# A change to a kernel

A Trainium2 kernel in raw Bass. Each change is traced through the code before it is run; then its result is given, and at the end why.

## The inputs

From the reference program:

~~~python
kernel_name = 'mk_gnn_preln_d2_gnn_r32_8db48f'
~~~

The reference program's inputs, by name, type and shape:

~~~text
x: float32 [625, 512]
src: int32 [10000]
dst: int32 [10000]
edge_type_3: int32 [10000]
node_type_3: int32 [625]
L0_gnn_W_rel: float32 [3, 512, 512]
L0_gnn_b_rel: float32 [3, 512]
L0_gnn_W_self: float32 [3, 512, 512]
L0_gnn_b_self: float32 [3, 512]
L1_gnn_W_qkv: float32 [1536, 512]
L1_gnn_b_qkv: float32 [1536]
L1_gnn_W_ff: float32 [512, 512]
L1_gnn_b_ff: float32 [512]
~~~

## The kernel

This version passes the check below. Parts that the changes do not touch are left out, as marked.

~~~python
from contextlib import ExitStack
import concourse.bass as bass
from concourse import mybir
F32 = mybir.dt.float32
F32R = mybir.dt.float32r
F16 = mybir.dt.float16
F8 = mybir.dt.float8e4
I32 = mybir.dt.int32
ALU = mybir.AluOpType
ACT = mybir.ActivationFunctionType
AX = mybir.AxisListType
P = 128
BIG = 1.0e30
EPS = 1e-5
EXACT16 = 2048
def gnn_kernel(nc, x_d, src_d, dst_d, etype_d, ntype_d, wrel_d, brel_d, wself_d, bself_d,
               wqkv_d, bqkv_d, wff_d, bff_d, out_d):
    N, D = x_d.shape
    E = src_d.shape[0]
    R = wrel_d.shape[0]
    T = wself_d.shape[0]
    DK = 64
    H = D // DK
    KD = D // P
    NT = -(-N // P)
    NP = NT * P
    LAST = N - (NT - 1) * P
    EL = 125
    EC = E // EL
    WIN = 32
    NW = NP // WIN
    G = 6
    HALF = NP // 2
    NWT = R + T
    SCALE = float(DK) ** -0.5
    NS, NPR = 3, 6
    assert (N, D, E, R, T) == (625, 512, 10000, 3, 3) and EC * EL == E
    with ExitStack() as ctx:
        def sb(name, shape, dt):
            return ctx.enter_context(nc.sbuf_tensor(name, shape, dt))
        def sem(name):
            return ctx.enter_context(nc.semaphore(name))
# ... lines 43 to 48 left out
        ybuf = sb("ybuf", [P, 2, D], F32)
        edges_i = sb("edges_i", [EC, 3, EL], I32)
        edge_keys = sb("edge_keys", [P, 2, 96], F32)
        ntype_i = sb("ntype_i", [NT, P], I32)
# ... lines 53 to 58 left out
        bqk = sb("bqk", [P, 2 * KD], F32)
        chunk_mm = sb("chunk_mm", [EC, 2], F32)
        win_iota = sb("win_iota", [NW, 2], F32)
        c_iota = sb("c_iota", [NW, 2, EC], F32)
        cover = sb("cover", [NW, 3, EC], F32)
        win_c = sb("win_c", [NW, 4], F32)
        bounds = sb("bounds", [1, 3, 32], I32)
        bounds_f = sb("bounds_f", [1, 4, 32], F32)
        stats = sb("stats", [P, NT, 6], F32)
# ... lines 68 to 77 left out
        Z_BYTES = 2 * KD * NP * 4
        W_BYTES = 2 * KD * D * 4
        RAW_BYTES = KD * D * 4
        ctx.enter_context(nc.sbuf_tensor("arena", [P, 167936 // 4], F32))
        arena0 = nc.sbuf_base - 167936
        at_byte = {}
        def place(name, offset, shape, dt):
            t = nc.alloc_sbuf_tensor_at(name, shape, dt, offset=arena0 + offset)
            return t
        o_z1, o_z0 = 0, Z_BYTES
# ... lines 88 to 90 left out
        o_ss = o_r4 + 4 * 4 * D * 2 * 4
        hT = place("hT", o_z1, [P, 2, KD, NP], F32R)
        zT = [place("zT_even", o_z0, [P, 2, KD, NP], F32R), place("zT_odd", o_z1, [P, 2, KD, NP], F32R)]
        h2T = place("h2T", o_z1, [P, 2, KD, NP], F32R)
# ... lines 95 to 102 left out
        mcount = place("mcount", o_r4 + 39040, [P, 2, 512], F32)
        edges_f = place("edges_f", o_r4 + 60544, [EC, 2, EL], F32)
        mlog = place("mlog", o_r4 + 43136, [P, 2, 512], F32)
        self_sum = place("self_sum", o_ss, [P, NT, D], F32)
# ... lines 107 to 120 left out
        banks = ctx.enter_context(nc.psum_tensor("banks", [P, 8, 512], F32))
# ... lines 122 to 133 left out
        s_win = sem("s_win")
        s_adj = sem("s_adj")
        s_res = sem("s_res")
        s_var = sem("s_var")
        s_norm0 = sem("s_norm0")
# ... lines 139 to 152 left out
        s_mask = sem("s_mask")
        s_qk = sem("s_qk")
        s_kcp = sem("s_kcp")
        s_kcl = sem("s_kcl")
        s_sc = sem("s_sc")
        s_smax = sem("s_smax")
        s_exp = sem("s_exp")
        s_tr = sem("s_tr")
        s_pta = sem("s_pta")
        s_ptd = sem("s_ptd")
        s_pv = sem("s_pv")
        s_norm = sem("s_norm")
        s_rb = sem("s_rb")
        s_rsb = sem("s_rsb")
        s_msg = sem("s_msg")
        s_mhi = sem("s_mhi")
        s_mlo = sem("s_mlo")
        s_ff = sem("s_ff")
        s_xb = sem("s_xb")
        s_x1 = sem("s_x1")
        s_fin = sem("s_fin")
        s_out = [sem("s_out0"), sem("s_out1")]
        side = {w: [] for w in range(NW)}
        side[1] = [("hT", 0, 0), ("hT", 1, 0)]
        side[2] = [("hT", 2, 0), ("hT", 3, 0)]
        side[3] = [("hT", 4, 0), ("self", 0, 0)]
        for n in range(1, T * NT):
            side[3 + n].append(("self", n // NT, n % NT))
        def z_units(r):
            return [("z", r, dt, half) for dt in range(KD) for half in range(2)]
        schedule = [("cnt", half, 0) for half in range(2)] + z_units(0) + z_units(1)
        for it in range(NT):
            schedule += [("gemm", 0, it), ("m", it, 0), ("m", it, 1)]
        schedule += z_units(2)
        wt_units = [("wt", g, kt) for g in range(3) for kt in range(KD)]
        for it in range(NT):
            schedule += [("gemm", 1, it)] + wt_units[3 * it:3 * it + 3]
        schedule += [("wt", 3, 0), ("wt", 3, 1)]
        for it in range(NT):
            schedule.append(("gemm", 2, it))
            if it >= 2:
                schedule.append(("h2T", it - 2, 0))
            schedule.append(("ln", it))
            if it == 0:
                schedule += [("wt", 3, 2), ("wt", 3, 3)]
        schedule += [("v", 0, 0), ("v", 1, 0), ("h2T", 3, 0), ("v", 2, 0), ("h2T", 4, 0), ("v", 3, 0), ("v", 4, 0)]
        schedule += [("k", a, half) for a in range(KD) for half in range(2)]
        schedule += [("q", a, half) for a in range(KD) for half in range(2)]
        ring = [u for w in range(NW) for u in side[w]] + [u for u in schedule if u[0] not in ("gemm", "ln")]
        number = {u: n for n, u in enumerate(ring)}
        def bank(u):
            return banks[:, 5 + number[u] % 3, :]
        def used_weights(eng, q):
            if q < T:
                eng.wait_ge(s_unit, number[("self", q, NT - 1)] + 1)
            else:
                eng.wait_ge(s_gemm, q - T + 1)
        act_units = [u for u in ring if u[0] in ("hT", "z", "wt", "h2T", "q", "k")]
        act_done = {u: n + 1 for n, u in enumerate(act_units)}
        m_units = [u for u in ring if u[0] == "m"]
        def m_cols(part):
            return (0, 4 * P) if part == 0 else (4 * P, P)
        attention = []
        LAG = 3
        for m in range(NT * H + 8):
            if m < NT * H:
                attention += [("score", m), ("smax", m)]
            if 0 <= m - LAG < NT * H:
                attention.append(("turn", m - LAG))
                attention += [("fill", f) for f in range(NT * NT * H // 4) if (4 * f + 3) // NT == m - LAG]
            if m < NT * H:
                attention.append(("exp", m))
            if m >= 10 and (m - 10) % H == 0 and (m - 10) // H < NT:
                attention.append(("norm", (m - 10) // H))
            if m >= 11 and (m - 11) % H == 0 and (m - 11) // H < NT:
                attention.append(("rb", (m - 11) // H))
            if m >= LAG + 3 and (m - LAG - 3) % 2 == 0 and (m - LAG - 3) // 2 < NT * KD:
                attention.append(("pv", (m - LAG - 3) // 2))
            if m >= LAG + 10 and (m - LAG - 10) % H == 0:
                attention.append(("msg", (m - LAG - 10) // H))
            if m >= LAG + 11 and (m - LAG - 11) % H == 0:
                attention += [("ff", (m - LAG - 11) // H), ("out", (m - LAG - 11) // H)]
        WINDOW_CHUNKS, BOUNDS, EDGE_KEYS, MASKS, BIASES = 6, 9, 10, 14, 16
# ... lines 236 to 265 left out
        def _(pool):
# ... lines 267 to 271 left out
                                    pattern=[[-1, P]], channel_multiplier=1).then_inc(s_fill, 1)
            nc.gpsimd.iota(win_iota[:], [[WIN, 2]], base=0, channel_multiplier=WIN,
                           allow_small_or_imprecise_dtypes=True).then_inc(s_fill, 1)
            nc.gpsimd.iota(c_iota[:, 0, :], [[1, EC]], base=1, channel_multiplier=0,
                           allow_small_or_imprecise_dtypes=True).then_inc(s_fill, 1)
            nc.gpsimd.iota(c_iota[:, 1, :], [[-1, EC]], base=EC, channel_multiplier=0,
                           allow_small_or_imprecise_dtypes=True).then_inc(s_fill, 1)
            nc.gpsimd.memset(edge_keys[:], -1.0).then_inc(s_fill, 1)
            nc.gpsimd.iota(iota[:], [[1, R * NP]], base=0, channel_multiplier=0,
                           allow_small_or_imprecise_dtypes=True).then_inc(s_fill, 1)
            pool.wait_ge(s_fill, 4)
            nc.gpsimd.tensor_copy(ident16[:], ident[:]).then_inc(s_fill, 1)
            nc.gpsimd.memset(sel6[:], 0.0).then_inc(s_fill, 1)
            nc.gpsimd.memset(mask6[:], 0.0).then_inc(s_fill, 1)
            nc.gpsimd.memset(eps_c[:], EPS).then_inc(s_fill, 1)
            pool.wait_ge(s_fill, 11)
            for r in range(R):
                nc.gpsimd.memset(sel6[:, r, r:r + 1], 1.0).then_inc(s_fill, 1)
            def weights_lo(q, kt):
                pool.wait_ge(s_whi, q + 1)
                nc.gpsimd.tensor_tensor(w_hl[q % 2][:, 1, kt], raw[q % 2][:, kt],
                                        w_hl[q % 2][:, 0, kt].bitcast(F32), ALU.subtract).then_inc(s_wlo, 1)
            pieces = {0: [(0, 0), (0, 1)], 1: [(0, 2), (0, 3)]}
            for q, w0 in ((1, 4), (2, 9), (3, 14)):
                for kt in range(KD):
                    pieces[w0 + kt] = [(q, kt)]
            for w in range(NW):
                for q, kt in pieces.get(w, []):
                    weights_lo(q, kt)
                if 10 <= w < 10 + NT:
                    it = w - 10
                    pool.wait_ge(s_h16hi, it + 1)
                    nc.gpsimd.tensor_tensor(h16[:, 1, it, :], in0[:, it, :], h16[:, 0, it, :], ALU.subtract
                                            ).then_inc(s_h16lo, 1)
            for kt in range(KD):
                weights_lo(4, kt)
            for n, u in enumerate(m_units):
                _, it, part = u
                c0, cn = m_cols(part)
                pool.wait_ge(s_ln, n + 1)
                pool.wait_ge(s_ufree, number[u] + 1)
                nc.gpsimd.tensor_tensor(mask_add[:, it, c0:c0 + cn], mask_add[:, it, c0:c0 + cn],
                                        mlog[:, n % 2, 0:cn], ALU.subtract).then_inc(s_mask, 1)
            for kt in range(KD):
                weights_lo(5, kt)
            for it in range(NT):
                pool.wait_ge(s_bias, 80)
                pool.wait_ge(s_y, it + 1)
                nc.gpsimd.tensor_tensor(xs[:, it, :], xs[:, it, :], bff_rows[:], ALU.add).then_inc(s_xb, 1)
            pool.wait_ge(s_xb, NT)
            for a in range(KD):
                pool.wait_ge(s_qk, 4 * (a + 1))
                for hh in range(2):
                    me, other = 64 * hh, 64 - 64 * hh
# ... lines 326 to 336 left out
        def _(act):
# ... lines 338 to 347 left out
            def weights_hi(q):
                act.wait_ge(s_raw[q % 2], 16 * (q // 2 + 1))
                if q >= 2:
                    used_weights(act, q - 2)
                nc.scalar.activation(w_hl[q % 2][:, 0], raw[q % 2][:], ACT.Copy).then_inc(s_whi, 1)
            def standard_deviation(layer, t0, t1, count):
                act.wait_ge(s_var, count)
                nc.scalar.activation(rstd[:, layer, t0:t1, 0], mv[:, layer, t0:t1, 1], ACT.Sqrt,
                                     bias=eps_c[:]).then_inc(s_std, 1)
            def store_window(w):
                act.wait_ge(s_win, w + 1)
                nc.scalar.activation(adjT[:, :, :, w * WIN:(w + 1) * WIN],
                                     banks[:, w % 2, 0:NT * R * WIN].rearrange("p (t r i) -> p t r i", t=NT, r=R),
                                     ACT.Copy).then_inc(s_adj, 1)
            act.wait_ge(s_fill, 16)
            nc.scalar.activation(warm[:, 0:1], eps_c[:], ACT.Sqrt)
# ... lines 364 to 366 left out
            def rows0(it):
                nc.scalar.activation(in0[:, it, :], xs[:, it, :], ACT.Relu, bias=shift0[:, it:it + 1],
                                     scale=rstd[:, 0, it, 1:2]).then_inc(s_y0, 1)
            def h16_hi(it):
                act.wait_ge(s_y0, it + 1)
                nc.scalar.activation(h16[:, 0, it, :], in0[:, it, :], ACT.Copy).then_inc(s_h16hi, 1)
            for it in range(NT):
                rows0(it)
            def unit_part(u):
                kind = u[0]
                if kind not in ("hT", "z", "wt", "h2T", "q", "k"):
                    return
                act.wait_ge(s_unit, number[u] + 1)
                if kind == "hT":
                    it = u[1]
                    ins = nc.scalar.activation(hT[:, 0, :, it * P:(it + 1) * P],
                                               bank(u).rearrange("p (k i) -> p k i", k=KD), ACT.Copy)
                elif kind == "h2T":
                    it = u[1]
                    ins = nc.scalar.activation(h2T[:, 0, :, it * P:(it + 1) * P],
                                               bank(u).rearrange("p (k i) -> p k i", k=KD), ACT.Relu)
                elif kind == "z":
                    _, r, dt, half = u
                    if u == ("z", 0, 0, 0):
                        act.wait_ge(s_h16lo, NT)
                    ins = nc.scalar.activation(zT[r % 2][:, 0, dt, half * HALF:(half + 1) * HALF],
                                               bank(u)[:, 0:HALF], ACT.Copy)
                elif kind == "wt":
                    _, g, kt = u
                    if u == ("wt", 0, 0):
                        act.wait_ge(s_mask, len(m_units))
                    to = wqkvT[:, 0, kt, g * D:(g + 1) * D] if g < 3 else wffT[:, 0, kt, :]
                    ins = nc.scalar.activation(to, bank(u), ACT.Copy)
                else:
                    _, a, half = u
                    n = a if kind == "k" else KD + a
                    if n == 0:
                        act.wait_ge(s_keys, BIASES)
                    if n >= 2:
                        act.wait_ge(s_qk, 4 * (n - 1))
                    ins = nc.scalar.activation(qk_f[:, n % 2, half * HALF:(half + 1) * HALF], bank(u)[:, 0:HALF],
                                               ACT.Identity, bias=bqk[:, n:n + 1],
                                               scale=-SCALE if kind == "q" else 1.0)
                ins.then_inc(s_uhi, 1)
            w_at = {4: 1, 9: 2, 14: 3, 19: 4}
            for w in range(NW):
                if w >= 1:
                    for u in side[w - 1]:
                        unit_part(u)
                store_window(w)
                if w in w_at:
                    weights_hi(w_at[w])
                if 10 <= w < 10 + NT:
                    h16_hi(w - 10)
            n_ln = 0
            for u in schedule:
                if u == ("z", 2, 0, 0):
                    weights_hi(5)
                if u[0] == "m":
                    cn = m_cols(u[2])[1]
                    act.wait_ge(s_mc, n_ln + 1)
                    if n_ln >= 2:
                        act.wait_ge(s_mask, n_ln - 1)
                    nc.scalar.activation(mlog[:, n_ln % 2, 0:cn], mcount[:, n_ln % 2, 0:cn], ACT.Ln
                                         ).then_inc(s_ln, 1)
                    n_ln += 1
                    continue
                if u[0] == "ln":
                    standard_deviation(1, u[1], u[1] + 1, 2 + u[1])
                    if u[1] == NT - 1:
                        nc.scalar.activation(warm[:, 1:2], eps_c[:], ACT.Exp)
                    continue
                if u[0] == "gemm":
                    continue
                unit_part(u)
                if u[0] == "k" and u[2] == 1:
                    a = u[1]
# ... lines 444 to 478 left out
        def _(dve):
            links = [0]
            def chain(ins):
                links[0] += 1
                ins.then_inc(s_chain, 1)
                dve.wait_ge(s_chain, links[0])
# ... lines 485 to 492 left out
            def statistics(layer, it):
                chain(nc.vector.bn_stats(stats[:, it, :], xs[:, it, :]))
                return nc.vector.bn_aggr(mv[:, layer, it, :], stats[:, it, :])
            def normalise(layer, it, to):
                nc.vector.tensor_scalar(to, xs[:, it, :], mv[:, layer, it, 0:1], rstd[:, layer, it, 1:2],
                                        ALU.subtract, ALU.mult).then_inc(s_y, 1)
            dve.wait_ge(s_fill, 8)
            dve.wait_ge(s_prep, 1)
            low = banks[0:NW, 2, 0:EC]
            high = banks[0:NW, 2, EC:2 * EC]
            chain(nc.vector.tensor_scalar(cover[:, 0, :], low, win_iota[:, 1:2], None, ALU.is_lt))
            chain(nc.vector.scalar_tensor_tensor(out=cover[:, 1, :], in0=high, scalar=win_iota[:, 0:1],
# ... lines 505 to 507 left out
            chain(nc.vector.tensor_tensor_reduce(cover[:, 2, :], cover[:, 1, :], c_iota[:, 1, :], 1.0, 0.0,
                                                 ALU.mult, ALU.max, win_c[:, 0:1]))
            chain(nc.vector.tensor_scalar(win_c[:, 0:1], win_c[:, 0:1], -1.0, float(EC), ALU.mult, ALU.add))
            nc.vector.tensor_scalar(win_c[:, 2:3], win_c[:, 0:1], float(EC - 1), None, ALU.min
                                    ).then_inc(s_keys, 1)
            dve.wait_ge(s_x, 32)
            statistics(0, 0)
            dve.wait_ge(s_prep, 2)
            brow = banks[0:1, 3, 0:2 * NW]
            chain(nc.vector.tensor_copy(bounds_f[:, 0:2, 0:NW], brow.rearrange("p (b w) -> p b w", b=2)))
            chain(nc.vector.scalar_tensor_tensor(out=bounds_f[:, 2, 0:NW], in0=bounds_f[:, 0, 0:NW], scalar=1.0,
                                                 in1=bounds_f[:, 1, 0:NW], op0=ALU.add, op1=ALU.max))
            chain(nc.vector.tensor_tensor(bounds_f[:, 3, 0:NW], bounds_f[:, 2, 0:NW], bounds_f[:, 0, 0:NW],
                                          ALU.subtract))
            chain(nc.vector.tensor_reduce(bounds_f[:, 3, 31:32], bounds_f[:, 3, 0:NW], AX.X, ALU.max))
            nc.vector.tensor_copy(bounds[:, 0, 0:NW], bounds_f[:, 0, 0:NW]).then_inc(s_keys, 1)
            nc.vector.tensor_copy(bounds[:, 1, 0:NW], bounds_f[:, 2, 0:NW]).then_inc(s_keys, 1)
            nc.vector.tensor_copy(bounds[:, 2, 0:1], bounds_f[:, 3, 31:32]).then_inc(s_keys, 1)
            dve.wait_ge(s_prep, 3)
            nc.vector.tensor_copy(edge_keys[0:EL, :, 0:EC], banks[0:EL, 4, 0:2 * EC].rearrange("p (k c) -> p k c", k=2)
                                  ).then_inc(s_keys, 1)
            for it in range(1, NT):
                ins = nc.vector.bn_stats(stats[:, it, :], xs[:, it, :])
            links[0] += 1
            ins.then_inc(s_chain, 1)
            dve.wait_ge(s_keys, BOUNDS)
            lo = load_bounds(dve, nc, bounds, 0, NW, EC)
            hi = load_bounds(dve, nc, bounds, 1, NW, EC)
            widest = dve.value_load(bounds[0:1, 2, 0:1], min_val=1, max_val=EC)
            asked = [dve.alloc_register(name=f"asked_dve_{i}") for i in range(2)]
            for par in range(2):
                dve.reg_mov(asked[par], G // 2)
            dve.wait_ge(s_chain, links[0])
            for it in range(1, NT):
                ins = nc.vector.bn_aggr(mv[:, 0, it, :], stats[:, it, :])
            ins.then_inc(s_var, 1)
            def masks():
                for t in range(T):
                    nc.vector.tensor_scalar(type_mask[:, :, t], banks[:, 4, 160:160 + NT], float(t), None,
                                            ALU.is_equal).then_inc(s_keys, 1)
                dve.wait_ge(s_fill, 16)
                dve.wait_ge(s_keys, MASKS - 1)
                nc.vector.tensor_copy(mask6[:, :, R:R + T], type_mask[:]).then_inc(s_keys, 1)
            def biases():
                dve.wait_ge(s_prep, 4)
                nc.vector.tensor_copy(bqk[:, 0:KD], banks[:, 2, 176 + KD:176 + 2 * KD]).then_inc(s_keys, 1)
                nc.vector.tensor_scalar(bqk[:, KD:2 * KD], banks[:, 2, 176:176 + KD], -SCALE, None, ALU.mult
                                        ).then_inc(s_keys, 1)
            def factors0():
                dve.wait_ge(s_std, 1)
                chain(nc.vector.reciprocal(rstd[:, 0, :, 1], rstd[:, 0, :, 0]))
                nc.vector.scalar_tensor_tensor(out=shift0[:], in0=mv[:, 0, :, 0], scalar=-1.0, in1=rstd[:, 0, :, 1],
                                               op0=ALU.mult, op1=ALU.mult).then_inc(s_norm0, 1)
            def hot_group(w, c):
                par = w % 2
                for k in range(G):
                    if k % (G // 2) == 0:
                        dve.wait_ge(s_slot[par], dve.snap(asked[par], min_val=1, max_val=1 << 20))
                        dve.reg_add(asked[par], asked[par], G // 2)
                        g, n = slice(k, k + G // 2), G // 2
                        nc.vector.tensor_tensor(
                            dst_hot[:, par, g].rearrange("p g (r i) -> p g r i", r=R),
                            iota[:, :, w * WIN:(w + 1) * WIN].unsqueeze(1).broadcast_to([P, n, R, WIN]),
                            edge_keys[:, 1, bass.ds(c + k, n)].unsqueeze(2).unsqueeze(3)
                            .broadcast_to([P, n, R, WIN]), ALU.is_equal).then_inc(s_dst[par], n)
                    nc.vector.tensor_scalar(src_hot[:, par, k, :], iota[:, 0, :],
                                            edge_keys[:, 0, bass.ds(c + k, 1)], None, ALU.is_equal
                                            ).then_inc(s_src[par], 1)
            def further_groups(w):
                with dve.If(hi[w] > lo[w] + G):
                    with dve.Fori(lo[w] + G, hi[w], G) as c:
                        hot_group(w, c)
            def residual(w):
                dve.wait_ge(s_adj, w + 1)
                with dve.If(widest > EXACT16 // EL):
                    nc.vector.tensor_tensor(
                        adjT_res[:, :, :, w * WIN:(w + 1) * WIN],
                        banks[:, w % 2, 0:NT * R * WIN].rearrange("p (t r i) -> p t r i", t=NT, r=R),
                        adjT[:, :, :, w * WIN:(w + 1) * WIN], ALU.subtract, saturate=False)
                nc.vector.engine_nop().then_inc(s_res, 1)
            def unit_part(u):
                kind = u[0]
                b = bank(u)
                dve.wait_ge(s_unit, number[u] + 1)
                if u in act_done:
                    dve.wait_ge(s_uhi, act_done[u])
                if kind in ("hT", "h2T"):
                    it = u[1]
                    to = hT if kind == "hT" else h2T
                    nc.vector.scalar_tensor_tensor(
                        out=to[:, 1, :, it * P:(it + 1) * P], in0=b.rearrange("p (k i) -> p k i", k=KD), scalar=0.0,
                        in1=to[:, 0, :, it * P:(it + 1) * P].bitcast(F32), op0=ALU.max, op1=ALU.subtract
                    ).then_inc(s_ufree, 1)
                elif kind == "self":
                    _, t, it = u
                    m = type_mask[:, it, t:t + 1]
                    if t == 0:
                        nc.vector.tensor_scalar(self_sum[:, it, :], b, m, None, ALU.mult).then_inc(s_ufree, 1)
                    else:
                        dve.wait_ge(s_ufree, number[("self", t - 1, it)] + 1)
                        nc.vector.scalar_tensor_tensor(out=self_sum[:, it, :], in0=b, scalar=m,
                                                       in1=self_sum[:, it, :], op0=ALU.mult, op1=ALU.add
                                                       ).then_inc(s_ufree, 1)
                elif kind == "cnt":
                    half = u[1]
                    nc.vector.tensor_copy(cnt6[:, half * HALF:(half + 1) * HALF], b[0:R + T, 0:HALF]
                                          ).then_inc(s_ufree, 1)
                elif kind == "z":
                    _, r, dt, half = u
                    cols = slice(half * HALF, (half + 1) * HALF)
                    nc.vector.tensor_tensor(zT[r % 2][:, 1, dt, cols], b[:, 0:HALF],
                                            zT[r % 2][:, 0, dt, cols].bitcast(F32), ALU.subtract
                                            ).then_inc(s_ufree, 1)
                elif kind == "wt":
                    _, g, kt = u
                    to = (lambda part: wqkvT[:, part, kt, g * D:(g + 1) * D]) if g < 3 else \
                         (lambda part: wffT[:, part, kt, :])
                    nc.vector.tensor_tensor(to(1), b, to(0).bitcast(F32), ALU.subtract).then_inc(s_ufree, 1)
                elif kind == "m":
                    _, it, part = u
                    n = m_units.index(u)
                    c0, cn = m_cols(part)
                    if n >= 2:
                        dve.wait_ge(s_ln, n - 1)
                    nc.vector.tensor_scalar(mcount[:, n % 2, 0:cn], b[:, 0:cn], 1.0, None, ALU.max
                                            ).then_inc(s_mc, 1)
                    nc.vector.tensor_scalar(mask_add[:, it, c0:c0 + cn], b[:, 0:cn], 0.0, BIG,
                                            ALU.is_equal, ALU.mult).then_inc(s_ufree, 1)
                elif kind == "v":
                    jt = u[1]
                    dve.wait_ge(s_bias, 80)
                    nc.vector.tensor_tensor(v_sb[:, jt, :], b, bv_rows[:], ALU.add).then_inc(s_ufree, 1)
                elif kind == "q":
                    nc.vector.engine_nop().then_inc(s_ufree, 1)
                    if u[2] == 1:
                        split_q(u[1])
                else:
                    nc.vector.engine_nop().then_inc(s_ufree, 1)
                    if u[2] == 1:
                        split_k(u[1])
            def split_q(a):
                f = qk_f[:, (KD + a) % 2, :]
                for hh in range(2):
                    me = 64 * hh
                    nc.vector.tensor_copy(q_st[me:me + 64, 2 * a + hh, :], f[me:me + 64]).then_inc(s_qk, 1)
                for hh in range(2):
                    me, other = 64 * hh, 64 - 64 * hh
                    dve.wait_ge(s_qk, 4 * (KD + a) + hh + 1)
                    nc.vector.tensor_tensor(q_st[other:other + 64, 2 * a + hh, :], f[me:me + 64],
                                            q_st[me:me + 64, 2 * a + hh, :].bitcast(F32), ALU.subtract
                                            ).then_inc(s_qk, 1)
            def split_k(a):
                f = qk_f[:, a % 2, :]
                for hh in range(2):
                    me = 64 * hh
                    nc.vector.tensor_copy(k_hi[me:me + 64, 2 * a + hh, :], f[me:me + 64]).then_inc(s_qk, 1)
                for hh in range(2):
                    me = 64 * hh
                    dve.wait_ge(s_qk, 4 * a + hh + 1)
                    nc.vector.tensor_tensor(k_lo[me:me + 64, 2 * a + hh, :], f[me:me + 64],
                                            k_hi[me:me + 64, 2 * a + hh, :].bitcast(F32), ALU.subtract
                                            ).then_inc(s_qk, 1)
            dve.wait_ge(s_keys, EDGE_KEYS)
            dve.wait_ge(s_fill, 9)
            hot_group(0, lo[0])
            factors0()
            hot_group(1, lo[1])
            masks()
            for w in range(NW):
                further_groups(w)
                if w + 2 < NW:
                    hot_group(w + 2, lo[w + 2])
                if w == 2:
                    biases()
                residual(w)
                for u in side[w]:
                    unit_part(u)
            for u in schedule:
                if u[0] == "ln":
                    it = u[1]
                    dve.wait_ge(s_acc, it + 1)
                    chain(nc.vector.tensor_tensor(self_sum[:, it, :], banks[:, it, :], self_sum[:, it, :],
                                                  ALU.add))
                    chain(nc.vector.scalar_tensor_tensor(out=xs[:, it, :], in0=self_sum[:, it, :], scalar=0.0,
                                                         in1=xs[:, it, :], op0=ALU.max, op1=ALU.add))
                    statistics(1, it).then_inc(s_var, 1)
                    dve.wait_ge(s_std, 2 + it)
                    chain(nc.vector.reciprocal(rstd[:, 1, it, 1:2], rstd[:, 1, it, 0:1]))
                    if it >= 2:
                        dve.wait_ge(s_unit, number[("h2T", it - 2, 0)] + 1)
                    normalise(1, it, ybuf[:, it % 2, :])
                elif u[0] != "gemm":
                    unit_part(u)
            for step in attention:
                kind, n = step
# ... lines 703 to 743 left out
        def _(pe):
            mm = nc.tensor.matmul
            PASSES = ((0, 0), (0, 1), (1, 0))
            pe.wait_ge(s_fill, 4)
            pe.wait_ge(s_keys, 2)
            for k in range(2):
                ins = mm(banks[0:NW, 2, k * EC:(k + 1) * EC], chunk_mm[:, k:k + 1].broadcast_to([EC, NW]),
                         ident[0:EC, 0:EC], start=(k == 0), stop=True, skip_group_check=True)
            ins.then_inc(s_prep, 1)
            pe.wait_ge(s_keys, WINDOW_CHUNKS)
            for k, col in enumerate((2, 1)):
                ins = mm(banks[0:1, 3, k * NW:(k + 1) * NW], win_c[:, col:col + 1], ident[0:NW, 0:NW],
                         start=(k == 0), stop=True, skip_group_check=True)
            ins.then_inc(s_prep, 1)
            for k in range(2):
                nc.tensor.transpose(banks[0:EL, 4, k * EC:(k + 1) * EC], edges_f[:, k, :], ident[0:EC, 0:EC])
            nc.tensor.transpose(banks[:, 4, 160:160 + NT], ntype_f[:], ident[0:NT, 0:NT]).then_inc(s_prep, 1)
            pe.wait_ge(s_keys, BOUNDS)
            pe.wait_ge(s_fill, 16)
            lo = load_bounds(pe, nc, bounds, 0, NW, EC)
            hi = load_bounds(pe, nc, bounds, 1, NW, EC)
            widest = pe.value_load(bounds[0:1, 2, 0:1], min_val=1, max_val=EC)
            filled = [pe.alloc_register(name=f"filled_pe_{i}") for i in range(2)]
            for par in range(2):
                pe.sem_inc(s_slot[par], G)
                pe.reg_mov(filled[par], G // 2)
            def turn(w, first):
                par = w % 2
                for k in range(G):
                    if k % (G // 2) == 0:
                        count = pe.snap(filled[par], min_val=1, max_val=1 << 20)
                        pe.wait_ge(s_src[par], count)
                        pe.wait_ge(s_dst[par], count)
                        pe.reg_add(filled[par], filled[par], G // 2)
                    for jt in range(NT):
                        ins = mm(banks[:, w % 2, jt * R * WIN:(jt + 1) * R * WIN],
                                 src_hot[:, par, k, jt * P:(jt + 1) * P], dst_hot[:, par, k, :],
                                 start=(first and k == 0 and jt == 0), stop=True, skip_group_check=True)
                    ins.then_inc(s_slot[par], 1)
            def window(w):
                if w >= 2:
                    pe.wait_ge(s_res, w - 1)
                turn(w, True)
                with pe.If(hi[w] > lo[w] + G):
                    with pe.Fori(lo[w] + G, hi[w], G):
                        turn(w, False)
                mm(banks[:, w % 2, 500:501], ident16[:], ident16[:, 0:1], start=False, stop=True,
                   skip_group_check=True).then_inc(s_win, 1)
            def take_bank(u):
                if number[u] >= 3:
                    pe.wait_ge(s_ufree, number[u] - 2)
            def unit(u):
                kind = u[0]
                take_bank(u)
                b = bank(u)
                if kind in ("hT", "h2T"):
                    it = u[1]
                    if kind == "hT":
                        pe.wait_ge(s_y0, it + 1)
                        rows = in0[:, it, :]
                    else:
                        pe.wait_ge(s_y, it + 1)
                        rows = ybuf[:, it % 2, :]
                    for kt in range(KD):
                        ins = nc.tensor.transpose(b[:, kt * P:(kt + 1) * P], rows[:, kt * P:(kt + 1) * P], ident[:])
                elif kind == "self":
                    _, t, it = u
                    if it == 0:
                        pe.wait_ge(s_wlo, KD * (t + 1))
                    if t == 0:
                        pe.wait_ge(s_ufree, number[("hT", it, 0)] + 1)
                    ins = gemm(b, hT, it, w_hl[t % 2], 0, D)
                elif kind == "cnt":
                    half = u[1]
                    cols = slice(half * HALF, (half + 1) * HALF)
                    if half == 0:
                        pe.wait_ge(s_adj, NW)
                        pe.wait_ge(s_res, NW)
                        pe.wait_ge(s_keys, MASKS)
                        pe.wait_ge(s_fill, 16)
                    for it in range(NT):
                        a, z = max(it * P, half * HALF), min((it + 1) * P, (half + 1) * HALF)
                        if a < z:
                            mm(b[0:R + T, a - half * HALF:z - half * HALF], mask6[:, it, :],
                               ident16[:, a - it * P:z - it * P], start=(a == half * HALF), stop=False,
                               skip_group_check=True)
                    with pe.If(widest > EXACT16 // EL):
                        for r in range(R):
                            for jt in range(NT):
                                mm(b[0:R + T, 0:HALF], sel6[:, r, :], adjT_res[:, jt, r, cols], start=False,
                                   stop=False, skip_group_check=True)
                    for r in range(R):
                        for jt in range(NT):
                            ins = mm(b[0:R + T, 0:HALF], sel6[:, r, :], adjT[:, jt, r, cols], start=False,
                                     stop=(r == R - 1 and jt == NT - 1), skip_group_check=True)
                elif kind == "z":
                    _, r, dt, half = u
                    cols = slice(half * HALF, (half + 1) * HALF)
                    if (r, dt, half) == (0, 0, 0):
                        pe.wait_ge(s_h16lo, NT)
                    feats = slice(dt * P, (dt + 1) * P)
                    pairs = [(p, jt) for jt in range(NT) for p in range(2)]
                    def add(adj, pick, start, stop):
                        for n, (p, jt) in enumerate(pick):
                            ins = mm(b[:, 0:HALF], h16[:, p, jt, feats], adj[:, jt, r, cols],
                                     start=(start and n == 0), stop=(stop and n == len(pick) - 1),
                                     skip_group_check=True)
                        return ins
                    add(adjT, pairs[:-1], True, False)
                    with pe.If(widest > EXACT16 // EL):
                        add(adjT_res, pairs, False, False)
                    ins = add(adjT, pairs[-1:], False, True)
                elif kind == "m":
                    _, it, part = u
                    tiles = range(4) if part == 0 else range(4, NT)
                    items = [(r, jt) for jt in tiles for r in range(R)]
                    def add(adj, pick, start, stop):
                        for n, (r, jt) in enumerate(pick):
                            rows = (jt - tiles[0]) * P
                            ins = mm(b[:, rows:rows + P], adj[:, jt, r, it * P:(it + 1) * P], ident16[:],
                                     start=(start and n == 0), stop=(stop and n == len(pick) - 1),
                                     skip_group_check=True)
                        return ins
                    add(adjT, items[:-1], True, False)
                    with pe.If(widest > EXACT16 // EL):
                        add(adjT_res, items, False, False)
                    ins = add(adjT, items[-1:], False, True)
# ... lines 871 to 877 left out
                elif kind in ("q", "k"):
                    _, a, half = u
                    o = (0 if kind == "q" else D) + a * P
                    if u == ("k", 0, 0):
                        pe.wait_ge(s_ufree, number[("h2T", NT - 1, 0)] + 1)
                    n = 0
                    for kt in range(KD):
                        for pw, ph in PASSES:
                            ins = mm(b[:, 0:HALF], wqkvT[:, pw, kt, o:o + P],
                                     h2T[:, ph, kt, half * HALF:(half + 1) * HALF],
                                     start=(n == 0), stop=(n == 3 * KD - 1))
                            n += 1
# ... lines 890 to 893 left out
            def gemm(to, lhs, it, weights, c0, cn, start=True):
                n = 0
                for kt in range(KD):
                    for pl, pw in PASSES:
                        ins = mm(to, lhs[:, pl, kt, it * P:(it + 1) * P], weights[:, pw, kt, c0:c0 + cn],
                                 start=(start and n == 0), stop=(n == 3 * KD - 1), skip_group_check=True)
                        n += 1
                return ins
            for w in range(NW):
                window(w)
                for u in side[w]:
                    unit(u)
                if w == 1:
                    pe.wait_ge(s_bias, 80)
                    nc.tensor.transpose(banks[:, 2, 176:176 + 3 * KD], bqkv_r[:], ident[0:3 * KD, 0:3 * KD]
                                        ).then_inc(s_prep, 1)
            for u in schedule:
                if u[0] == "ln":
                    continue
# ... lines 913 to 927 left out
            for step in attention:
                kind, n = step
                if kind == "score":
# ... lines 931 to 936 left out
                    if n >= 2:
                        pe.wait_ge(s_smax, n - 1)
                    for half in range(2):
                        cols = slice(half * HALF, (half + 1) * HALF)
                        for p, k in enumerate((k_hi, k_lo)):
                            ins = mm(banks[:, 2 * (n % 2) + half, 0:HALF], q_st[:, h, it * P:(it + 1) * P],
                                     k[:, h, cols], start=(p == 0), stop=(p == 1))
                    ins.then_inc(s_sc, 1)
                elif kind == "turn":
                    pe.wait_ge(s_exp, n + 1)
                    if n == 0:
                        pe.wait_ge(s_ufree, len(ring))
                    for jt in range(NT):
                        s = n * NT + jt
# ... lines 951 to 982 left out
                elif kind == "ff":
# ... lines 984 to 991 left out
                    ins.then_inc(s_ff, 1)
def load_bounds(eng, nc, bounds, row, nw, last):
    _, values = nc.values_load_multi_w_load_instructions(
        bounds[0:1, row, 0:nw], engines=(eng.engine,), min_val=0, max_val=last,
        skip_runtime_bounds_check_because="the vector engine clamped them")
    return values
INPUTS = ["x", "src", "dst", "edge_type_3", "node_type_3", "L0_gnn_W_rel", "L0_gnn_b_rel", "L0_gnn_W_self",
          "L0_gnn_b_self", "L1_gnn_W_qkv", "L1_gnn_b_qkv", "L1_gnn_W_ff", "L1_gnn_b_ff"]
def kernel(**inputs):
# ... lines 1001 to 1005 left out
    for name in INPUTS:
        a = np.ascontiguousarray(inputs[name])
        arrays[f"in_{name}_dram"] = a
        args.append(nc.dram_tensor(f"in_{name}_dram", a.shape, mybir.dt.from_np(a.dtype), kind="ExternalInput").ap())
    shape = inputs["x"].shape
    args.append(nc.dram_tensor("out_0_dram", shape, F32, kind="ExternalOutput").ap())
# ... lines 1012 to 1015 left out
~~~

## The check

Each version is built for the chip and then run in the instruction-level simulator with its race detector on. The run must end, and the outputs must be finite and agree with the reference within bounds. A version can fail by a data race, a semaphore race, a deadlock, NaN or inf, wrong values, a read of memory that it has not written, or a refusal by the build. The simulator fills memory that was never written with NaN and refuses most reads of bytes that still belong to an earlier tile. The race detector takes semaphore waits and drains, with what follows from them, as order. Queue order serves between TensorE's matmuls and transposes, except in the row-tile case below; on another engine it does not order a compute instruction's write after an earlier compute instruction's read, whatever the distance. It also counts as data races, when nothing orders them, two engines on one PSUM bank and 32-partition quadrant, reads included; two matmuls from different row tiles of one tiling mode into one bank and quadrant; and two Pool instructions in which different Q7 cores both read or both write the same 16 partitions, the cores being counted from each operand's start partition. A wait on an engine's compute instruction covers its earlier compute instructions. Most reads of SBUF or PSUM bytes last written under another tensor's name are refused, padding included.

## Change 1, to the kernel above

~~~diff
--- before.py
+++ after.py
@@ -173,14 +173,17 @@
         s_fin = sem("s_fin")
         s_out = [sem("s_out0"), sem("s_out1")]
         side = {w: [] for w in range(NW)}
-        side[1] = [("hT", 0, 0), ("hT", 1, 0)]
-        side[2] = [("hT", 2, 0), ("hT", 3, 0)]
-        side[3] = [("hT", 4, 0), ("self", 0, 0)]
-        for n in range(1, T * NT):
-            side[3 + n].append(("self", n // NT, n % NT))
+        side[0] = [("hT", 0, 0), ("hT", 1, 0)]
+        for it in range(2, NT):
+            side[it - 1].append(("hT", it, 0))
+        for n in range(T * NT):
+            side[1 + n].append(("self", n // NT, n % NT))
+        first_half = [("cnt", 0, 0)] + [("z", 0, dt, 0) for dt in range(KD)]
+        for n, u in enumerate(first_half):
+            side[NW - len(first_half) + n].append(u)
         def z_units(r):
             return [("z", r, dt, half) for dt in range(KD) for half in range(2)]
-        schedule = [("cnt", half, 0) for half in range(2)] + z_units(0) + z_units(1)
+        schedule = [u for u in [("cnt", 1, 0)] + z_units(0) + z_units(1) if u not in first_half]
         for it in range(NT):
             schedule += [("gemm", 0, it), ("m", it, 0), ("m", it, 1)]
         schedule += z_units(2)
@@ -292,14 +295,14 @@
                 nc.gpsimd.tensor_tensor(w_hl[q % 2][:, 1, kt], raw[q % 2][:, kt],
                                         w_hl[q % 2][:, 0, kt].bitcast(F32), ALU.subtract).then_inc(s_wlo, 1)
             pieces = {0: [(0, 0), (0, 1)], 1: [(0, 2), (0, 3)]}
-            for q, w0 in ((1, 4), (2, 9), (3, 14)):
+            for q, w0 in ((1, 2), (2, 6), (3, 11)):
                 for kt in range(KD):
                     pieces[w0 + kt] = [(q, kt)]
             for w in range(NW):
                 for q, kt in pieces.get(w, []):
                     weights_lo(q, kt)
-                if 10 <= w < 10 + NT:
-                    it = w - 10
+                if 8 <= w < 8 + NT:
+                    it = w - 8
                     pool.wait_ge(s_h16hi, it + 1)
                     nc.gpsimd.tensor_tensor(h16[:, 1, it, :], in0[:, it, :], h16[:, 0, it, :], ALU.subtract
                                             ).then_inc(s_h16lo, 1)
@@ -408,7 +411,7 @@
                                                ACT.Identity, bias=bqk[:, n:n + 1],
                                                scale=-SCALE if kind == "q" else 1.0)
                 ins.then_inc(s_uhi, 1)
-            w_at = {4: 1, 9: 2, 14: 3, 19: 4}
+            w_at = {3: 1, 6: 2, 11: 3, 16: 4}
             for w in range(NW):
                 if w >= 1:
                     for u in side[w - 1]:
@@ -416,8 +419,8 @@
                 store_window(w)
                 if w in w_at:
                     weights_hi(w_at[w])
-                if 10 <= w < 10 + NT:
-                    h16_hi(w - 10)
+                if 8 <= w < 8 + NT:
+                    h16_hi(w - 8)
             n_ln = 0
             for u in schedule:
                 if u == ("z", 2, 0, 0):
@@ -532,8 +535,6 @@
             ins.then_inc(s_chain, 1)
             dve.wait_ge(s_keys, BOUNDS)
             lo = load_bounds(dve, nc, bounds, 0, NW, EC)
-            hi = load_bounds(dve, nc, bounds, 1, NW, EC)
-            widest = dve.value_load(bounds[0:1, 2, 0:1], min_val=1, max_val=EC)
             asked = [dve.alloc_register(name=f"asked_dve_{i}") for i in range(2)]
             for par in range(2):
                 dve.reg_mov(asked[par], G // 2)
@@ -558,9 +559,9 @@
                 chain(nc.vector.reciprocal(rstd[:, 0, :, 1], rstd[:, 0, :, 0]))
                 nc.vector.scalar_tensor_tensor(out=shift0[:], in0=mv[:, 0, :, 0], scalar=-1.0, in1=rstd[:, 0, :, 1],
                                                op0=ALU.mult, op1=ALU.mult).then_inc(s_norm0, 1)
-            def hot_group(w, c):
+            def hot_group(w, c, ks=range(G)):
                 par = w % 2
-                for k in range(G):
+                for k in ks:
                     if k % (G // 2) == 0:
                         dve.wait_ge(s_slot[par], dve.snap(asked[par], min_val=1, max_val=1 << 20))
                         dve.reg_add(asked[par], asked[par], G // 2)
@@ -669,9 +670,12 @@
                                             ).then_inc(s_qk, 1)
             dve.wait_ge(s_keys, EDGE_KEYS)
             dve.wait_ge(s_fill, 9)
-            hot_group(0, lo[0])
+            hot_group(0, lo[0], range(0, G // 2))
             factors0()
+            hot_group(0, lo[0], range(G // 2, G))
             hot_group(1, lo[1])
+            hi = load_bounds(dve, nc, bounds, 1, NW, EC)
+            widest = dve.value_load(bounds[0:1, 2, 0:1], min_val=1, max_val=EC)
             masks()
             for w in range(NW):
                 further_groups(w)
@@ -789,6 +793,9 @@
                         turn(w, False)
                 mm(banks[:, w % 2, 500:501], ident16[:], ident16[:, 0:1], start=False, stop=True,
                    skip_group_check=True).then_inc(s_win, 1)
+            def adjacency_of(half):
+                pe.wait_ge(s_adj, NW // 2 * (half + 1))
+                pe.wait_ge(s_res, NW // 2 * (half + 1))
             def take_bank(u):
                 if number[u] >= 3:
                     pe.wait_ge(s_ufree, number[u] - 2)
@@ -816,9 +823,8 @@
                 elif kind == "cnt":
                     half = u[1]
                     cols = slice(half * HALF, (half + 1) * HALF)
+                    adjacency_of(half)
                     if half == 0:
-                        pe.wait_ge(s_adj, NW)
-                        pe.wait_ge(s_res, NW)
                         pe.wait_ge(s_keys, MASKS)
                         pe.wait_ge(s_fill, 16)
                     for it in range(NT):
@@ -839,6 +845,7 @@
                 elif kind == "z":
                     _, r, dt, half = u
                     cols = slice(half * HALF, (half + 1) * HALF)
+                    adjacency_of(half)
                     if (r, dt, half) == (0, 0, 0):
                         pe.wait_ge(s_h16lo, NT)
                     feats = slice(dt * P, (dt + 1) * P)
~~~

### Trace

1. Hunks in order.
- `side`/`schedule`: moves the hT units to `side[0..3]` and the self units to `side[1..15]`. It puts `("cnt",0,0)` and four `("z",0,dt,0)` units in `side[15..19]` and drops those five from `schedule`. `ring`, `number`, `act_done` and banks 5-7 follow.
- Pool: `w_hl` low pieces for q=1,2,3 start at w=2,6,11; h16 low parts run at w=8..12.
- ACT: `w_at` becomes `{3:1, 6:2, 11:3, 16:4}`; `h16_hi` runs at 8..12.
- DVE: the `hi` and `widest` loads move after `hot_group(1, ...)`; `hot_group` gains `ks`, and group 0 is split around `factors0()`.
- PE: `adjacency_of(half)` waits s_adj and s_res for 10 or 20, called from cnt and z.

2. The layout by hand: NT=5, NW=20, KD=4, T=3. `side[0]`=hT0,hT1; `side[1]`=hT2,self(0,0); `side[2]`=hT3,self(0,1); `side[3]`=hT4,self(0,2); `side[4]`=self(0,3); `side[5]`=self(0,4). Self t=1 fills 6..10 and t=2 fills 11..15. `NW - 5 + n` gives cnt0 in 15 and z dt=0,1,2,3 in 16,17,18,19. Ring numbers: 25 side units, so z(0,0,3,0) is 24, cnt1 is 25, z(0,0,0,1) is 26 and z(0,0,1,1) is 27. No unit is lost or doubled in `ring`.

3. Early trip: can hT0 in `side[0]` stall PE before window 1? It waits `s_y0 >= 1`. ACT runs `rows0` before its window loop, after the DVE's `factors0`, which is issued before DVE's window loop. The slots for groups 0 and 1 come from `pe.sem_inc(s_slot[par], G)` ahead of any window. ACT handles hT0 at w=1 before `store_window(1)`; DVE handles it after `residual(0)`, which needs only s_adj 1. There is no cycle.

4. Is each self weight ready? self(0,0) waits s_wlo 4, from pool pieces at w=0,1; it also waits hT0 freed, number 0, s_ufree 1. self(1,0), in `side[6]`, waits s_wlo 8; ACT issues `weights_hi(1)` at w=3. Does the earlier `weights_hi(2)` overwrite `w_hl[0]` in use? `used_weights(act, 0)` waits for s_unit of self(0,4), issued by PE in `side[5]`; ACT asks at w=6. q=3 at w=11 waits self(1,4) of `side[10]`, and q=4 at w=16 waits self(2,4) of `side[15]`. Each awaited unit lies one window back. The pool low parts follow `pool.wait_ge(s_whi, q + 1)`, so they inherit that order.

5. h16: ACT `h16_hi(it)` at 8+it; pool waits `s_h16hi` it+1. At w=8 pool first needs s_whi 3, supplied at ACT's w=6; at w=11 it needs s_whi 4, supplied in ACT's w=11 before `h16_hi(3)`. All five low parts exist by w=12, and PE's z in `side[16]` waits `s_h16lo` NT. That is satisfiable.

6. Does the half-column read outrun the adjacency? Columns 0..319 are windows 0..9, covered by s_adj 10 and s_res 10. Half 1 needs 20, and cnt1 is the first schedule entry. The m units read all columns but sit later on PE, behind cnt1's wait. Windows 16..19 write banks 0 and 1, while units use 5-7.

7. DVE loads: `hot_group` uses only `lo`; the first `hi` use is `further_groups(0)`, after the moved load. BOUNDS was already waited for. Split group 0 calls k=0..2 then 3..5, and `k % 3 == 0` fires at 0 and 3, so counts are unchanged.

8. Last trip, `side[19]`: do all three engines visit z(0,0,3,0)? PE: `window(w)` then `for u in side[w]: unit(u)`, w=19 included. DVE: `residual(w)` then `for u in side[w]: unit_part(u)`, included. ACT: `if w >= 1: for u in side[w - 1]: unit_part(u)` with `w in range(NW)`, so the last list visited is `side[18]`. The next printed ACT code is `n_ln = 0` and `for u in schedule:`, and z(0,0,3,0) is in `first_half`, so the filter removed it. Formerly self ended in `side[17]`, leaving 18 and 19 empty. ACT now never evaluates this unit.

9. Is DVE then stuck or released wrongly? `act_units` begins hT×5, z(0,0,0..3,0), so `act_done` of the missing unit is 9. ACT has made 8 increments of s_uhi after `side[18]`. PE issues number 24, then 25 (s_ufree 23), then 26 (s_ufree 24). Unit 23 is freed by DVE at `side[18]`, so 26 can run. ACT's next unit is z(0,0,0,1), waiting s_unit 27; PE meets it, and ACT raises s_uhi to 9. DVE's `dve.wait_ge(s_uhi, act_done[u])` for z(0,0,3,0) therefore passes.

10. What does DVE then read? `zT[r % 2][:, 0, dt, cols].bitcast(F32)` with r=0, dt=3, columns 0..319: bytes 7680..8959 of `zT_even`. ACT's other writes are dt=0..2 of half 0 and, at this point, dt=0 columns 320..639 (bytes 1280..2559). Nothing wrote 7680..8959 under `zT_even`. The arena is shared, so those bytes are either never written or last written under another tensor's name; the placement lines are left out, but either case is a refused read. PSUM bank 5+24%3=5 holds the finished matmul, so the other operand is sound.

11. Later consequence: ACT's total stays one short of `len(act_units)`, so the DVE wait for the final q unit could never be met. That is a hang, but it comes long after step 10. The wait in step 9 is met in order by ACT alone, so no race comes earlier from it. ACT's z writes over the reused arena follow `act.wait_ge(s_h16lo, NT)` at z(0,0,0,0), still executed in `side[16]`.

12. Weighing: the moved waits and weights close. The skipped ACT unit is certain on every schedule. It is first met as DVE's low-part subtraction reading a high part that was never written as `zT_even`; the end hang ranks second. Kernel and unit bodies are partly left out, but the ACT window loop and its schedule loop head are printed whole. The forecast is a refused read of unwritten or foreign bytes.

Verdict before the run: it reads memory that it has not written, or goes out of bounds (chance of passing: 3 in 100).

### Result

The version read memory that it had not written, or went out of bounds.

~~~text
RuntimeError: Attempt to read data for sbuf tensor zT_even_50 (id: 43) accessed memory that's potentially conflicting with
  - in0_67 (line 85, 
~~~

## Trying a fix

Steps 8 to 10 found this fault. The message names a read of `zT_even` on bytes that conflict with `in0`, whose placement is left out; it is cut after "line 85", which is its own number for `in0`. The repair must let ACT visit `side[NW - 1]`, in ring order, before `schedule`.

~~~diff
--- before.py
+++ after.py
@@ -422,4 +422,6 @@
                 if 8 <= w < 8 + NT:
                     h16_hi(w - 8)
+            for u in side[NW - 1]:
+                unit_part(u)
             n_ln = 0
             for u in schedule:
~~~

ACT now writes the high part of z(0,0,3,0) and raises s_uhi to 9 before DVE subtracts. PE issues unit 24 once s_ufree reaches 22, which `side[16]` supplies, so no cycle appears, and the total again equals `len(act_units)`. The remaining risk is a left-out placement: half-0 z and cnt results are now written during windows 15 to 19, perhaps over bytes still in use. That is less likely than a pass. Chance of passing: 85 in 100.

The patched version passed the check.

The run confirms that one late visit to `side[NW - 1]` is enough for this check, though the patched version was not run on a chip. The patch cures the fault: ACT supplies the missing copy and its increment. It gives up no part of the change, and the printed code shows no other place to mend. The placement risk named in the forecast did not show. One reading above is corrected: "line 85" is no number of `in0`'s own. Counted in the kernel, it is the `nc.alloc_sbuf_tensor_at` line inside `place`, which every tensor made through `place` shares.

## Why change 1 failed

The deciding rule is the check's: most reads of bytes last written under another tensor's name are refused. Before the change, the empty last list kept ACT's one-window lag harmless. The message prints no instruction, but the printed code singles out DVE's subtraction: DVE's earlier reads of `zT_even` take bytes that ACT wrote, and PE's unit 27, ahead of every `gemm`, waits until DVE has freed unit 24.

A chip would be harmed too, by the code: the low part is formed from stale bytes, and the short count later blocks DVE (not run).

The trace in hindsight. The forecast was right, and step 8 decided it. Steps 9 and 10 carry it to the read; recounted, 8 increments, `act_done` 9 and bytes 7680..8959 all hold.

Step 11 is false in placing the hang at "the final q unit". DVE at `("z", 1, 3, 1)` needs s_uhi 21, but ACT has made 20 and its next activation unit is `("z", 2, 0, 0)`. Before that ACT waits `s_mc` 1 at `("m", 0, 0)`, which DVE raises only after `("z", 1, 3, 1)`. That hang still comes after the bad read (not run). Step 12's "end hang" repeats the misplacement. The unit written z(0,0,3,0) is `("z", 0, 3, 0)` in the code. The patched version lacks it.

The result settles step 10's doubt: the bytes belonged to `in0`.

To carry over. When work moves into the last slots of a per-window list that one engine consumes a window late, check that this engine also drains the final list after its loop; a shared counting semaphore can be filled by a later unit and hide the skip.
